# A change to a kernel

A Trainium2 kernel in raw Bass. Each change is traced through the code before it is run; then its result is given, and at the end why.

## The inputs

From the reference program:

~~~python
kernel_name = 'mk_vit_tower_cls_d2_tok_img1024_r4_52c7d8'
~~~

The reference program's inputs, by name, type and shape:

~~~text
x: float32 [16, 3, 96, 96]
cls_tok: float32 [1, 1, 256]
L0_tok_W_lin: float32 [256, 768]
L0_tok_b_lin: float32 [256]
L0_tok_class_token: float32 [1, 1, 256]
L0_tok_position_embeddings: float32 [1, 37, 256]
L0_attn_Wq: float32 [256, 1024]
L0_attn_Wk: float32 [256, 1024]
L0_attn_Wv: float32 [256, 1024]
L0_attn_Wg: float32 [256, 1024]
L0_attn_Wa: float32 [256, 16]
L0_attn_ba: float32 [16]
L0_attn_Wo: float32 [1024, 256]
L0_attn_gn_w: float32 [1024]
L0_attn_gn_b: float32 [1024]
L0_ffn_w_q: float32 [256, 512]
L0_ffn_w_k: float32 [256, 512]
L0_ffn_w_gate: float32 [256, 64]
L0_ffn_value_experts: float32 [8, 8, 256, 64]
L0_ffn_output_experts: float32 [8, 8, 64, 256]
L1_attn_key: float32 [512, 2, 256]
L1_attn_value: float32 [512, 2, 256]
L1_attn_mag_q: float32 []
L1_attn_dir_q: float32 [256, 256]
L1_attn_A_q: float32 [8, 256]
L1_attn_B_q: float32 [256, 8]
L1_attn_bias_q: float32 [256]
L1_attn_mag_v: float32 []
L1_attn_dir_v: float32 [256, 256]
L1_attn_A_v: float32 [8, 256]
L1_attn_B_v: float32 [256, 8]
L1_attn_bias_v: float32 [256]
L1_attn_k_w: float32 [256, 256]
L1_attn_k_b: float32 [256]
L1_attn_out_w: float32 [256, 256]
L1_attn_out_b: float32 [256]
L1_ffn_choice_w: float32 [8, 256]
L1_ffn_w1: float32 [8, 256, 512]
L1_ffn_w2: float32 [8, 512, 256]
~~~

## The kernel

This version passes the check below. Parts that the changes do not touch are left out, as marked.

~~~python
from contextlib import ExitStack
import numpy as np
import concourse.bass as bass
from concourse import mybir
F32 = mybir.dt.float32
F32R = mybir.dt.float32r
BF16 = mybir.dt.bfloat16
I32 = mybir.dt.int32
ALU = mybir.AluOpType
ACT = mybir.ActivationFunctionType
AXX = mybir.AxisListType.X
B, S, D = 16, 38, 256
T = B * S
HB, HT = B // 2, T // 2
NP = 36
KC = D // 128
FC0 = 6
GMAX = 114
H0, C0 = 16, 8
# ... lines 20 to 25 stand in the diff
RING = 4
RAW, SPLIT, PIECE = 3, 5, 1024
NX = 20500
NACT = 4 * T
EPS = 1e-5
VEC = dict(b_lin=(0, 2), cls=(2, 2), class_tok=(4, 2), bias_q=(6, 2), k_b=(8, 2), out_b=(10, 2),
           gn_w=(12, 8), gn_b=(20, 8), mag_q=(28, 1), mag_v=(29, 1), even=(30, 1), odd=(31, 1))
NVEC = 32
CST = dict(ident=(0, 128), mean=(128, 128), ones=(256, 128), gn_block=(384, 128), after=(512, 128),
           neg_upto=(640, 128), pos_of=(768, S), image_of=(806, 6 * B), iota=(902, CAP), desc=(911, E0),
           position=(919, S))
# ... lines 37 to 40 left out
def psum_order():
    out = []
    add = lambda reader, *name: out.append((name, reader))
    halves = (0, 1)
    def norm(n):
        for hf in halves:
            add("dve", "mean", n, hf)
        for hf in halves:
            add("act", "var", n, hf)
    for hf in halves:
        for mc in range(KC):
# ... lines 52 to 75 left out
        for kc in range(KC):
# ... lines 77 to 89 left out
        for hf in halves:
# ... lines 91 to 95 left out
    for hf in halves:
# ... lines 97 to 100 left out
    for c in range(-1, C1):
# ... lines 102 to 114 left out
        if c < C1 - 1:
            for hf in halves:
                add("dve", "pv1", c + 1, hf)
        if c < C1 - 2:
            if c >= 0:
                project1(c + 2)
            for e in range(2):
# ... lines 122 to 141 stand in the diff
    norm(3)
    add("dve", "route")
    for g2 in range(3):
# ... lines 145 to 149 left out
    for hf in halves:
# ... lines 151 to 159 left out
    for hf in halves:
        for mc in range(KC):
# ... lines 162 to 182 left out
PIECES = pieces()
# ... lines 184 to 186 left out
SPLITS1 = {-1: {2: (16,), 6: (17,)}, 0: {1: (18,), 3: (19,), 5: (20,), 7: (21,)},
           1: {0: (22,), 1: (23,), 3: (24,), 5: (25,), 7: (26,)}, 2: {0: (27,), 2: (28,), 4: (29,)}, 3: {}}
MASKS = 11
def build(nc, io):
    with ExitStack() as ctx:
        def sem(name):
            return ctx.enter_context(nc.semaphore(name))
        def sb(name, shape, dt=F32):
            return ctx.enter_context(nc.sbuf_tensor(name, shape, dt))
        h = sb("h", [128, KC, T])
        hn = sb("hn", [128, KC, T])
        hn_hi = sb("hn_hi", [128, KC, T], F32R)
        hn_lo = sb("hn_lo", [128, KC, T], F32R)
# ... lines 200 to 207 stand in the diff
        vec = sb("vec", [128, NVEC])
        rows = sb("rows", [128, 16 + 256])
        tokadd = sb("tokadd", [128, KC, S])
        eps_col = sb("eps_col", [128, 1])
        one_col = sb("one_col", [128, 1])
        ln_one = sb("ln_one", [128, 1])
        after = sb("after", [128, 128], F32R)
        kb_even_odd = sb("kb_even_odd", [128, 2, KC])
# ... lines 216 to 220 left out
        ident = cst[:, 0:128]
        def const(name):
            o, n = CST[name]
            return cst[:, o:o + n]
        def constb(name):
            o, n = CSB[name]
            return csb[:, o:o + n]
        def col(name, i=0):
            o = VEC[name][0] + i
            return vec[:, o:o + 1]
# ... lines 231 to 242 left out
        cut = Cut(small_w)
        wgate1 = cut(128, "p (k n) -> p k n", k=KC)
        wa0 = cut(32, "p (k n) -> p k n", k=KC)
        dora_w = [cut(512, "p (k n) -> p k n", k=KC) for _ in range(2)]
        wk2, wout2 = (cut(512, "p (k n) -> p k n", k=KC) for _ in range(2))
        choice3 = cut(16, "p (k n) -> p k n", k=KC)
        cut = Cut(region_x)
# ... lines 250 to 253 left out
        cut = Cut(region_x)
# ... lines 255 to 271 left out
        junk = gsq[:, 0:D]
        assert cut.at <= NX
        fro = sb("fro", [128, 16])
        cut = Cut(region_x)
        q1, k1 = ([cut(T) for _ in range(2)] for _ in range(2))
        prob1 = [by_group(cut(1216)) for _ in range(2)]
# ... lines 278 to 284 stand in the diff
        onehot_t = cut(T // 2, dt=BF16)
# ... lines 286 to 298 stand in the diff
        pwork = cut(6 * E3, "p (g n) -> p g n", g=6)
        psum3 = cut(6, "p (g n) -> p g n", g=6)
        pspread = cut(6 * 128, "p (g n) -> p g n", g=6)
        pt = cut(2 * GMAX)
# ... lines 303 to 314 left out
        before = cut(S * S, "p (a b) -> p a b", a=S)
# ... lines 316 to 332 left out
        tiles_filled = sem("tiles_filled")
        act_evac = sem("act_evac")
        dve_evac = sem("dve_evac")
# ... lines 336 to 357 left out
        wo_mms = sem("wo_mms")
        wo_added = sem("wo_added")
        onehot_done = sem("onehot_done")
# ... lines 361 to 374 stand in the diff
        probs_done = sem("probs_done")
        spread_done = sem("spread_done")
        rank_done = sem("rank_done")
# ... lines 378 to 384 left out
        before_set = sem("before_set")
        def filled(*name):
            return TILE_NO[name] + 1
        def evacuated(*name):
            return READ_NO[name][1]
        def bank(*name):
            return ring[TILE_NO[name] % RING]
# ... lines 392 to 401 left out
        def part1(parts, i):
            if i < 2:
                return parts[i][0:GMAX, :]
            return parts[2][0:76, 152 * (i - 2):152 * (i - 1)]
# ... lines 406 to 409 left out
        def _(sp):
# ... lines 411 to 427 left out
            for m in range(2 * E3):
                if m == 0:
                    sp.wait_ge(wo_added, 2)
                elif 3 <= m < 6:
                    sp.wait_ge(lo_done, max(n for n in range(len(PIECES)) if n % RAW == m - 3) + 1)
# ... lines 433 to 443 left out
        def _(pe):
            mm = nc.tensor.matmul
            next_tile = [0]
            def open_tile(*name):
                n = next_tile[0]
                assert PSUM_TILES[n][0] == name, (PSUM_TILES[n], name)
                next_tile[0] += 1
                if n >= RING:
                    before_it, reader = PSUM_TILES[n - RING]
                    if reader == "act":
                        pe.wait_ge(act_evac, evacuated(*before_it))
                    else:
                        pe.wait_ge(dve_evac, evacuated(*before_it))
                return ring[n % RING]
# ... lines 458 to 481 left out
            def project(name, w, rhs, n_out=1):
                p = open_tile(*name)
                for kc in range(KC):
                    last = mm(p[:, 0:rhs.shape[2]], w[:, kc, :], rhs[:, kc, :],
                              start=(kc == 0), stop=(kc == KC - 1))
                last.then_inc(tiles_filled, 1)
# ... lines 488 to 491 left out
                    p = open_tile("tok", hf, mc)
# ... lines 493 to 535 left out
            for c in range(C0 + 3):
                if c < C0:
                    if c % 4 == 0:
                        w = piece("v0", c // 4)
                        for gi, (t0, r) in enumerate(GRP):
                            p = open_tile("v0", c // 4, gi)
                            for kc in range(KC):
                                tok = (slice(None), kc, slice(t0, t0 + r))
# ... lines 544 to 562 left out
                if c == C0 + 2:
                    pe.wait_ge(loaded["lora"], 16)
                    for w in range(2):
                        for kc in range(KC):
                            p = open_tile("dora", w, kc)
                            mm(p[:, 0:D], lora[:, (2 * w) * D + kc * 128:(2 * w) * D + (kc + 1) * 128],
                               lora[:, (2 * w + 1) * D:(2 * w + 2) * D], start=True, stop=True).then_inc(tiles_filled, 1)
                if c >= 3:
                    wo(c - 3)
                if 1 <= c <= C0:
# ... lines 573 to 575 left out
                    for hf in range(2):
                        p = open_tile("pv0", l, hf)
                        for par in range(2):
                            for gi, (t0, r) in enumerate(GRP):
                                if t0 // HT == hf:
# ... lines 581 to 583 left out
                                    hd = 128 * (l % 4) + 64 * par
# ... lines 585 to 599 left out
                if 1 <= c <= C0:
                    pe.wait_ge(gsq_read, c)
                    p = open_tile("gn", c - 1)
                    mm(p[:, 0:32], const("gn_block"), gsum, start=True, stop=True).then_inc(tiles_filled, 1)
            norm(1)
            pe.wait_ge(dora_sq, 4)
            p = open_tile("fro")
            mm(p[:, 0:4], const("ones"), fro[:, 0:4], start=True, stop=True).then_inc(tiles_filled, 1)
# ... lines 608 to 623 left out
            def score1(c, i):
                pe.wait_ge(act_evac, evacuated("k1", c, 1))
# ... lines 626 to 631 left out
                mm(p[0:r, 0:n], constb("ident")[0:r, 0:r], neg[0:r, 0:n], start=True, stop=True)
                for x, (t0, r) in enumerate(groups):
                    last = mm(p[0:r, x * r:(x + 1) * r], q1[c % 2][64 * par:64 * par + 64, t0:t0 + r],
                              k1[c % 2][64 * par:64 * par + 64, t0:t0 + r], start=False, stop=True,
                              skip_group_check=True)
                last.then_inc(tiles_filled, 1)
# ... lines 638 to 646 stand in the diff
                    for hf in range(2):
                        last = three(acc[mc][hf][:, 0:HT], w, (act_hi, act_lo), (slice(None), slice(at, at + 128)),
                                     (slice(None), slice(o + hf * HT, o + (hf + 1) * HT)),
                                     i == 0, i == E0 * C1 - 1)
                last.then_inc(expert_mms, 1)
# ... lines 652 to 661 left out
            def choose(j):
                if j < E0 * C1:
                    c, e = j // E0, j % E0
                    sel = constb("select")[0:64, (e * C1 + c) * 128:(e * C1 + c + 1) * 128]
                    for hf in range(2):
                        p = open_tile("sel", j, hf)
                        mm(p[:, 0:HT], sel, onehot_t[0:64, hf * HT:(hf + 1) * HT],
                           start=True, stop=True).then_inc(tiles_filled, 1)
            def weights_transposed(c):
                pe.wait_ge(prob1_done, 4 * c + 4)
# ... lines 672 to 685 left out
            def weighted_values(c):
                pe.wait_ge(dve_evac, evacuated("vt1", c, 1))
                pe.wait_ge(act_evac, evacuated("pt1", c, 2))
                for hf in range(2):
                    p = open_tile("pv1", c, hf)
# ... lines 691 to 712 left out
            pe.wait_ge(act_evac, evacuated("onehot_t", 1))
# ... lines 714 to 739 left out
                        value(E0 * (c + 2) + e)
            norm(2)
# ... lines 742 to 799 stand in the diff
                            o2t[:, :, hf * HT:(hf + 1) * HT])
            norm(3)
            pe.wait_ge(loaded["choice"], 16)
            p = open_tile("route")
# ... lines 804 to 831 left out
            pe.wait_ge(act_evac, evacuated("x_tok", 2))
# ... lines 833 to 852 left out
            for e in range(E3 + 1):
# ... lines 854 to 864 left out
                if e >= 1:
                    m = 2 * e - 1
                    pe.wait_ge(mlp_loaded[m % 6], 16 * (m // 6 + 1))
                    pe.wait_ge(act_evac, evacuated("hid", e - 1, 1))
# ... lines 869 to 895 left out
        def _(act):
            stepped = [0]
            A = nc.scalar.activation
# ... lines 899 to 922 left out
            def split(n):
                act.wait_ge(piece_loaded[n % RAW], 16 * (n // RAW + 1))
                if n >= SPLIT:
                    s, v = last_use(n - SPLIT)
                    act.wait_ge(s, v)
                width = PIECES[n][1]
                A(w_hi[:, n % SPLIT, 0:width], raw[:, n % RAW, 0:width], ACT.Copy).then_inc(hi_done, 1)
# ... lines 930 to 955 left out
            for c in range(C0 + 2):
                if c < C0:
                    for i in range(4):
# ... lines 959 to 962 left out
                        A(tanh_qk[i], bank(name, c, hf)[:, 0:HT], ACT.Tanh, scale=0.5).then_inc(tanh_done, 1)
                    for i in range(3):
# ... lines 965 to 968 left out
                        A(decay[i][0:r, :], bank("decay", c, i)[0:r, 0:4 * r], ACT.Exp).then_inc(act_evac, 1)
                if 1 <= c <= C0:
                    for hf in range(2):
# ... lines 972 to 974 left out
                        A(osb[(c - 1) % 2][:, hf * HT:(hf + 1) * HT], bank("pv0", c - 1, hf)[:, 0:HT],
                          ACT.Copy).then_inc(act_evac, 1)
                    act.wait_ge(act_evac, evacuated("pv0", c - 1, 1))
                    if c >= 2:
                        act.wait_ge(gsq_read, c - 1)
                    A(gsq, osb[(c - 1) % 2], ACT.Square).then_inc(gsq_done, 1)
                for n in SPLITS0[c]:
                    split(n)
                if c < C0:
                    for hf in range(2):
# ... lines 985 to 987 left out
                        A(tanh_g[c % 3][:, hf * HT:(hf + 1) * HT], bank("g0", c, hf)[:, 0:HT], ACT.Tanh,
                          scale=0.5).then_inc(act_evac, 1)
                if c >= 2:
# ... lines 991 to 995 left out
                    A(act_hi[:, o:o + T], osb[l % 2], ACT.Copy).then_inc(og_hi_done, 1)
            act.wait_ge(dve_evac, evacuated("dora", 1, 1))
            for w in range(2):
                for kc in range(KC):
                    A(junk[:, :], dora_w[w][:, kc, :], ACT.Square,
                      accum_out=fro[:, 2 * w + kc:2 * w + kc + 1]).then_inc(dora_sq, 1)
# ... lines 1002 to 1009 left out
            last.then_inc(act_evac, 1)
            def project1(c):
                for name, dst in (("q1", q1), ("k1", k1)):
                    for hf in range(2):
                        act.wait_ge(tiles_filled, filled(name, c, hf))
                        A(dst[c % 2][:, hf * HT:(hf + 1) * HT], bank(name, c, hf)[:, 0:HT],
                          ACT.Copy).then_inc(act_evac, 1)
            def exponential(c, i):
                pr = part1(prob1[c % 2], i)
                act.wait_ge(dve_evac, evacuated("score1", c, i))
                A(pr, pr, ACT.Exp, scale=64 ** -0.5).then_inc(exp1_done, 1)
# ... lines 1021 to 1033 stand in the diff
            for hf in range(2):
                act.wait_ge(tiles_filled, filled("onehot_t", hf))
                A(onehot_t[0:64, hf * HT:(hf + 1) * HT], bank("onehot_t", hf)[0:64, 0:HT],
                  ACT.Copy).then_inc(act_evac, 1)
            for j in range(3):
                choose(j)
            split(15)
            for c in range(-1, C1):
                for e in range(E0):
                    if c < C1 - 1 and e < E0 - 2:
# ... lines 1044 to 1052 stand in the diff
                                act.wait_ge(tiles_filled, filled("pv1", c, 1))
                            act.wait_ge(tiles_filled, filled("pt1", c + 1, i))
                            A(prob1t[i][0:r, :], bank("pt1", c + 1, i)[0:r, 0:4 * r], ACT.Copy).then_inc(act_evac, 1)
                    for n in SPLITS1[c].get(e, ()):
                        split(n)
# ... lines 1058 to 1064 stand in the diff
                if c < C1 - 2:
                    if c >= 0:
                        project1(c + 2)
# ... lines 1068 to 1098 stand in the diff
                last = A(pwork[0:r, a:b, :], pwork[0:r, a:b, :], ACT.Exp)
            last.then_inc(exp3_done, 1)
            for g2 in range(3):
                r = GRP[2 * g2][1]
                act.wait_ge(tiles_filled, filled("x_tok", g2))
                A(x_tok[0:r, 2 * g2:2 * g2 + 2, :], bank("x_tok", g2)[0:r, :].rearrange("p (g n) -> p g n", g=2),
                  ACT.Copy).then_inc(act_evac, 1)
            for hf in range(2):
                act.wait_ge(tiles_filled, filled("scatter_t", hf))
                p = bank("scatter_t", hf)
                A(scatter_t[0:72, hf * HT:(hf + 1) * HT], p[0:72, 0:HT], ACT.Copy).then_inc(act_evac, 1)
            for e in range(E3):
                for f2 in range(2):
# ... lines 1112 to 1115 left out
                    A(hid[e % 2][:, n * f2:n * f2 + n], bank("hid", e, f2)[:, 0:n], ACT.Silu).then_inc(act_evac, 1)
            for b2 in range(8):
                act.wait_ge(tiles_filled, filled("y_tok", b2))
                p = bank("y_tok", b2)
                A(y_tok[0:72, 2 * b2:2 * b2 + 2, :], p[0:72, :].rearrange("p (b n) -> p b n", b=2),
                  ACT.Copy).then_inc(act_evac, 1)
        @block.vector
        def _(dve):
            V = nc.vector
            stepped = [0]
            def settle(ins):
                ins.then_inc(dve_step, 1)
                stepped[0] += 1
                dve.wait_ge(dve_step, stepped[0])
            def norm(n, position_major=False):
                for hf in range(2):
                    dve.wait_ge(tiles_filled, filled("mean", n, hf))
                    p = bank("mean", n, hf)
                    if n:
                        dve.wait_ge(normed, 2 * (n - 1) + hf + 1)
                        dve.wait_ge(squared, 2 * (n - 1) + hf + 1)
# ... lines 1137 to 1142 stand in the diff
                    if position_major:
                        for kc in range(KC):
                            o = hn[:, kc, :].rearrange("p (s b) -> p b s", b=B)[:, hf * HB:(hf + 1) * HB, :]
                            last = V.tensor_tensor(o, images(hc[:, hf, kc]), images(rstd[:, hf]), ALU.mult)
# ... lines 1147 to 1162 left out
            for hf in range(2):
                for mc in range(KC):
                    dve.wait_ge(tiles_filled, filled("tok", hf, mc))
# ... lines 1166 to 1170 left out
            dve.wait_ge(dve_evac, evacuated("tok", 1, KC - 1))
# ... lines 1172 to 1182 left out
            dve.wait_ge(loaded["rows"], 16)
# ... lines 1184 to 1195 left out
            def v_tiles(quad, some=range(6)):
                for gi in some:
                    r = GRP[gi][1]
                    dve.wait_ge(tiles_filled, filled("v0", quad, gi))
                    V.tensor_copy(v0[quad][0:r, gi, :], bank("v0", quad, gi)[0:r, :]).then_inc(dve_evac, 1)
# ... lines 1201 to 1266 left out
            for w in range(2):
                dve.wait_ge(loaded[f"dora{w}"], 16)
                for kc in range(KC):
                    dve.wait_ge(tiles_filled, filled("dora", w, kc))
                    p = bank("dora", w, kc)
                    V.tensor_tensor(dora_w[w][:, kc, :], dora_w[w][:, kc, :], p[:, 0:D], ALU.add).then_inc(dve_evac, 1)
# ... lines 1273 to 1281 left out
            dve.wait_ge(tiles_filled, filled("fro"))
            p = bank("fro")
            V.tensor_copy(fro[:, 10:14], p[:, 0:4]).then_inc(dve_evac, 1)
            dve.wait_ge(dve_evac, evacuated("fro"))
            f2 = fro[:, 10:14].rearrange("p (w k) -> p w k", w=2)
            V.tensor_tensor(fro[:, 4:6], f2[:, :, 0], f2[:, :, 1], ALU.add).then_inc(fro_done, 1)
            dve.wait_ge(act_evac, evacuated("gate1"))
# ... lines 1289 to 1302 left out
            def score1(c, i):
                r, n = (GMAX, 4) if i < 2 else (76, 2)
                dve.wait_ge(tiles_filled, filled("score1", c, i))
                p3 = bank("score1", c, i)[0:r, 0:n * r].rearrange("p (x j) -> p x j", x=n)
                nm = negmax1[0:r, 4 * i:4 * i + n]
# ... lines 1308 to 1310 left out
                V.tensor_tensor(part1(prob1[c % 2], i).rearrange("p (x j) -> p x j", x=n), p3,
                                nm.unsqueeze(2).to_broadcast([r, n, r]), ALU.add).then_inc(dve_evac, 1)
            def weights1(c, i):
# ... lines 1314 to 1320 left out
                V.tensor_tensor(sm, sm, gmax[0:r, g0_:g1_, 2 * c + i % 2], ALU.mult).then_inc(scale1_done, 1)
            def value(j):
                for hf in range(2):
# ... lines 1324 to 1328 left out
                    else:
                        dve.wait_ge(act_evac, evacuated("sel", j, hf))
# ... lines 1331 to 1333 left out
            def values_transposed(c):
                for i, (r, a, b) in enumerate(both):
                    dve.wait_ge(tiles_filled, filled("vt1", c, i))
                    if c:
                        dve.wait_ge(tiles_filled, filled("pv1", c - 1, 1))
                    V.tensor_tensor(vals[0:r, a:b, :].rearrange("p g (h k) -> p g h k", h=2),
                                    bank("vt1", c, i)[0:r, 0:128 * (b - a)].rearrange("p (g h k) -> p g h k", h=2, k=64),
                                    gmax[0:r, a:b, 2 * c:2 * c + 2].unsqueeze(3).to_broadcast([r, b - a, 2, 64]),
                                    ALU.mult).then_inc(dve_evac, 1)
            def low_half(c):
                for hf in range(2):
# ... lines 1345 to 1352 stand in the diff
                i = E0 * c + e
                if i >= 4:
                    dve.wait_ge(expert_mms, i - 3)
# ... lines 1356 to 1365 stand in the diff
            for i in range(4):
                weights1(0, i)
            value(1)
            for c in range(-1, C1):
# ... lines 1370 to 1386 left out
            dve.wait_ge(expert_mms, E0 * C1)
            for hf in range(2):
                for mc in range(KC):
                    hh = h[:, mc, hf * HT:(hf + 1) * HT]
                    last = V.tensor_tensor(hh, hh, acc[mc][hf][:, 0:HT], ALU.add)
                last.then_inc(experts_added, 1)
# ... lines 1393 to 1432 stand in the diff
                    p = bank("out2", hf, mc)
                    hh = h[:, mc, :].rearrange("p (b s) -> p s b", s=S)[:, 19 * hf:19 * hf + 19, :]
                    V.scalar_tensor_tensor(hh, p[:, 0:HT].rearrange("p (s b) -> p s b", b=B), col("out_b", mc), hh,
# ... lines 1436 to 1461 left out
            V.tensor_copy(pt[:, 0:GMAX].rearrange("p (i s) -> p i s", i=3),
                          p[:, 0:S].unsqueeze(1).to_broadcast([128, 3, S])).then_inc(dve_evac, 1)
# ... lines 1464 to 1468 left out
            dve.wait_ge(before_set, 1)
# ... lines 1470 to 1472 left out
            V.tensor_copy(ranks[:, 1:3], ranks[:, 0:1].to_broadcast([128, 2, S])).then_inc(rank_done, 1)
            dve.wait_ge(tiles_filled, filled("rank_t"))
            p = bank("rank_t")
            V.tensor_copy(ptt[0:GMAX, :], p[0:GMAX, 0:256]).then_inc(dve_evac, 1)
# ... lines 1477 to 1502 left out
        def _(pool):
            G = nc.gpsimd
            G.memset(eps_col[:, :], EPS)
            G.memset(one_col[:, :], 1.0).then_inc(consts_set, 1)
# ... lines 1507 to 1509 left out
            G.memset(exponents[:, 2:4], -1.0).then_inc(consts_set, 1)
            pool.wait_ge(consts_set, 2)
            stepped = [0]
            def settle(ins):
                ins.then_inc(pool_step, 1)
                stepped[0] += 1
                pool.wait_ge(pool_step, stepped[0])
            def split(n):
                width = PIECES[n][1]
                pool.wait_ge(hi_done, n + 1)
                G.tensor_tensor(w_lo[:, n % SPLIT, 0:width], raw[:, n % RAW, 0:width],
                                w_hi[:, n % SPLIT, 0:width].bitcast(F32), ALU.subtract).then_inc(lo_done, 1)
# ... lines 1522 to 1543 left out
            for c in range(C0 + 2):
# ... lines 1545 to 1555 left out
                if 1 <= c <= C0:
# ... lines 1557 to 1562 left out
                    G.tensor_scalar(gshift[l % 2], gtmp, half_b[:, l:l + 1], None, ALU.add).then_inc(gscale_done, 1)
            split(14)
            pool.wait_ge(fro_done, 1)
            settle(G.tensor_tensor(fro[:, 6:8], fro[:, 4:6], exponents[:, 0:2], ALU.pow))
            settle(G.tensor_scalar(fro[:, 6:8], fro[:, 6:8], 1e-8, None, ALU.add))
# ... lines 1568 to 1597 stand in the diff
                last = G.tensor_tensor(pspread[0:r, g].rearrange("p (b e) -> p b e", e=E3),
                                       probs[0:r, g, :].unsqueeze(1).to_broadcast([r, B, E3]),
                                       image_of[0:r, g].unsqueeze(2).to_broadcast([r, B, E3]), ALU.mult)
            last.then_inc(spread_done, 1)
            pool.wait_ge(pick_done, 1)
            G.tensor_tensor(pickw[0:GMAX, :].rearrange("p (a c) -> p a c", c=CAP),
                            pick[0:GMAX, :].rearrange("p (a c) -> p a c", c=CAP),
                            ptt[0:GMAX, 0:128].unsqueeze(2).to_broadcast([GMAX, 128, CAP]),
                            ALU.mult).then_inc(pickw_done, 1)
def constants():
# ... lines 1608 to 1624 left out
    put(f, CST, "position", np.tile(np.arange(S), (128, 1)))
# ... lines 1626 to 1632 left out
    put(b, CSB, "same_pos", np.tile(np.where(i[:, None] % 32 // B == np.arange(32)[None] // B, 0, -1e30), (1, 16)))
# ... lines 1634 to 1638 left out
    sel = np.zeros((H1, E0, E0, C1, 2, 64))
    for e in range(E0):
        for hd in range(H1):
# ... lines 1642 to 1647 left out
def part(g, kind, i, j=0):
# ... lines 1649 to 1661 left out
def lay_out(i):
# ... lines 1663 to 1681 left out
    even = (np.arange(128) // HD2 % 2 == 0).astype(np.float32)[:, None]
    put("even", even)
    put("odd", 1 - even)
    rows = np.broadcast_to(np.concatenate([g["L0_attn_ba"], g["L1_attn_bias_v"]])[None], (128, 16 + D))
# ... lines 1686 to 1712 left out
~~~

## The check

Each version is built for the chip and then run in the instruction-level simulator with its race detector on. The run must end, and the outputs must be finite and agree with the reference within bounds. A version can fail by a data race, a semaphore race, a deadlock, NaN or inf, wrong values, a read of memory that it has not written, or a refusal by the build. The simulator fills memory that was never written with NaN and refuses most reads of bytes that still belong to an earlier tile.

## Change 1, to the kernel above

~~~diff
--- before.py
+++ after.py
@@ -20,6 +20,8 @@
 H1, E0, C1 = 8, 8, 4
 H2, HD2 = 16, 16
 SG = ((0, 128), (128, 128), (256, 128), (384, 128), (512, 96))
+QUADS = T // 32
+RUN2 = ((0, 320), (320, 288))
 E3, F3, CAP = 8, 512, S * 2 // 8
 GRP = ((0, 114), (114, 114), (304, 114), (418, 114), (228, 76), (532, 76))
 BY_HALF = (0, 1, 4, 2, 3, 5)
@@ -122,20 +124,19 @@
                 choose(E0 * (c + 2) + e + 1)
                 value(E0 * (c + 2) + e)
     norm(2)
-    for hf in halves:
-        for mc in range(KC):
-            add("act", "q2", hf, mc)
-            add("act", "k2", hf, mc)
+    for mc in range(KC):
+        for run in range(2):
+            add("dve", "q2", mc, run)
+            add("act", "k2", mc, run)
+    for j in range(4):
+        add("dve", "score2", 0, j)
     for sg in range(5):
         add("dve", "v2", sg)
-    for part in range(2):
-        for j in range(4):
-            add("dve", "score2", j, part)
-    for sg in range(5):
-        for qd in range(SG[sg][1] // 32):
-            add("dve", "pv2", sg, qd)
-    for sg in range(5):
-        add("act", "o2t", sg)
+    for j in range(4):
+        add("dve", "score2", 1, j)
+    for mc in range(KC):
+        for qd in range(4):
+            add("dve", "pv2", mc, qd)
     for hf in halves:
         for mc in range(KC):
             add("dve", "out2", hf, mc)
@@ -200,8 +201,8 @@
         raw = sb("raw", [128, RAW, PIECE])
         w_hi = sb("w_hi", [128, SPLIT, PIECE], F32R)
         w_lo = sb("w_lo", [128, SPLIT, PIECE], F32R)
-        act_hi = sb("act_hi", [128, NACT], F32R)
-        act_lo = sb("act_lo", [128, NACT], F32R)
+        act_hl = sb("act_hl", [128, 2, NACT], F32R)
+        act_hi, act_lo = act_hl[:, 0], act_hl[:, 1]
         cst = sb("cst", [128, NCST])
         csb_bits = sb("csb", [128, NCSB], mybir.dt.uint16)
         csb = csb_bits[:, :].bitcast(BF16)
@@ -278,7 +279,8 @@
         prob1t = by_group(cut(1216))
         vals = cut(6 * 128, "p (g n) -> p g n", g=6)
         vt = cut(T)
-        gout_hi, gout_lo = cut(T), cut(T)
+        gout_hl = cut(2 * T, "p (x n) -> p x n", x=2)
+        gout_hi, gout_lo = gout_hl[:, 0], gout_hl[:, 1]
         gate, onehot, ohwork = (cut(6 * 64, "p (g n) -> p g n", g=6) for _ in range(3))
         gmax, ohmax = (cut(48, "p (g n) -> p g n", g=6) for _ in range(2))
         negmax1, sum1 = cut(32), [cut(16) for _ in range(2)]
@@ -286,13 +288,13 @@
         chosen = [cut(T) for _ in range(MASKS)]
         assert cut.at <= NX
         cut = Cut(region_x)
-        q2, keven, kodd, o2t = (cut(KC * T, "p (k n) -> p k n", k=KC) for _ in range(4))
-        v2 = cut(5 * H2 * 17, "p (g h n) -> p g h n", g=5, h=H2)
-        prob2 = [[cut(n) for _ in range(4)] for n in (512, 128)]
-        prob2t = [[cut(n) for _ in range(4)] for n in (512, 128)]
-        o2 = cut(5 * D, "p (g n) -> p g n", g=5)
-        rden2 = cut(5 * H2, "p (g n) -> p g n", g=5)
-        negmax2 = cut(128)
+        q2 = cut(KC * T, "p (k n) -> p k n", k=KC)
+        kpair = cut(KC * QUADS * 64, "p (k q e t) -> p k q e t", k=KC, e=2, t=32)
+        o2t = cut(KC * 640, "p (k n) -> p k n", k=KC)
+        v2 = cut(5 * D, "p (g n) -> p g n", g=5)
+        prob2 = [cut(320) for _ in range(8)]
+        prob2t = [cut(320) for _ in range(8)]
+        negmax2, rden2 = cut(80), cut(80)
         assert cut.at <= NX
         cut = Cut(region_x)
         probs = cut(6 * E3, "p (g n) -> p g n", g=6)
@@ -361,14 +363,16 @@
         exp1_done = sem("exp1_done")
         scale1_done = sem("scale1_done")
         prob1_done = sem("prob1_done")
-        masked_dve = sem("masked_dve")
-        masked_pool = sem("masked_pool")
+        masked = sem("masked")
         expert_mms = sem("expert_mms")
         experts_added = sem("experts_added")
         dora_done = sem("dora_done")
         dora_sq = sem("dora_sq")
         fro_done = sem("fro_done")
         exp2_done = sem("exp2_done")
+        rden2_done = sem("rden2_done")
+        prob2_scaled = sem("prob2_scaled")
+        o2_even_done = sem("o2_even_done")
         prob2t_done = sem("prob2t_done")
         exp3_done = sem("exp3_done")
         shifted3 = sem("shifted3")
@@ -638,9 +642,7 @@
             def through_expert(c, e):
                 w = piece("oexp", c, e // 4)
                 i = E0 * c + e
-                pe.wait_ge(masked_dve, i + 1)
-                if e:
-                    pe.wait_ge(masked_pool, (i + 1) // 2)
+                pe.wait_ge(masked, i + 1)
                 o = T * (i % 4)
                 for mc in range(KC):
                     at = D * (e % 4) + 128 * mc
@@ -742,58 +744,49 @@
             pe.wait_ge(normed, 6)
             pe.wait_ge(dora_done, 1)
             pe.wait_ge(loaded["k2"], 16)
-            for hf in range(2):
-                tok = hn[:, :, hf * HT:(hf + 1) * HT]
-                for mc in range(KC):
-                    project(("q2", hf, mc), dora_w[0][:, :, mc * 128:(mc + 1) * 128], tok)
-                    project(("k2", hf, mc), wk2[:, :, mc * 128:(mc + 1) * 128], tok)
+            for mc in range(KC):
+                for run, (t0, n) in enumerate(RUN2):
+                    tok = hn[:, :, t0:t0 + n]
+                    project(("q2", mc, run), dora_w[0][:, :, mc * 128:(mc + 1) * 128], tok)
+                    project(("k2", mc, run), wk2[:, :, mc * 128:(mc + 1) * 128], tok)
+            def scores2(mc):
+                pe.wait_ge(act_evac, evacuated("k2", mc, 1))
+                pe.wait_ge(dve_evac, evacuated("q2", mc, 1))
+                for j0 in (0, 2):
+                    p = [open_tile("score2", mc, j) for j in (j0, j0 + 1)]
+                    for i in range(2):
+                        mm(p[i][:, 0:320], constb("ident"), constb("same_pos")[:, 0:320], start=True, stop=True)
+                    for quad in range(QUADS):
+                        qd, sg = quad % 4, quad // 4
+                        for i in range(2):
+                            rows2 = slice(32 * (j0 + i), 32 * (j0 + i) + 32)
+                            last = mm(p[i][32 * qd:32 * qd + 32, 64 * sg:64 * sg + 64],
+                                      q2[rows2, mc, 32 * quad:32 * quad + 32],
+                                      kpair[rows2, mc, quad].rearrange("p e t -> p (e t)"),
+                                      start=False, stop=True, skip_group_check=True)
+                    last.then_inc(tiles_filled, 2)
+            scores2(0)
             for sg, (t0, r) in enumerate(SG):
                 p = open_tile("v2", sg)
                 for kc in range(KC):
                     last = mm(p[0:r, 0:D], hn[:, kc, t0:t0 + r], dora_w[1][:, kc, :],
                               start=(kc == 0), stop=(kc == KC - 1))
                 last.then_inc(tiles_filled, 1)
-            pe.wait_ge(act_evac, evacuated("k2", 1, KC - 1))
-            for part in range(2):
-                rows2, groups2 = (128, range(4)) if part == 0 else (96, range(4, 5))
-                n = 128 * len(groups2)
+            scores2(1)
+            pe.wait_ge(dve_evac, evacuated("v2", 4))
+            for mc in range(KC):
+                p = [open_tile("pv2", mc, qd) for qd in range(4)]
                 for j in range(4):
-                    p = open_tile("score2", j, part)
-                    mm(p[0:rows2, 0:n], constb("ident")[0:rows2, 0:rows2], constb("same_pos")[0:rows2, 0:n],
-                       start=True, stop=True)
-                    for sg in groups2:
-                        for qd in range(SG[sg][1] // 32):
-                            t0 = SG[sg][0] + 32 * qd
-                            for x in range(4):
-                                k = kodd if x % 2 else keven
-                                o = 128 * (sg % 4) + 32 * x
-                                last = mm(p[32 * qd:32 * qd + 32, o:o + 32],
-                                          q2[32 * j:32 * j + 32, x // 2, t0:t0 + 32],
-                                          k[32 * j:32 * j + 32, x // 2, t0:t0 + 32],
-                                          start=False, stop=True, skip_group_check=True)
-                    last.then_inc(tiles_filled, 1)
-            pe.wait_ge(dve_evac, evacuated("v2", 4))
-            for sg in range(5):
-                part = sg // 4
-                pe.wait_ge(prob2t_done, 4 * part + 4)
-                for qd in range(SG[sg][1] // 32):
-                    p = open_tile("pv2", sg, qd)
-                    rows2 = slice(32 * qd, 32 * qd + 32)
-                    for hd in range(H2):
-                        j, x = hd % 8 // 2, 2 * (hd // 8) + hd % 2
-                        o = 128 * (sg % 4) + 32 * x
-                        last = mm(p[rows2, hd * 17:hd * 17 + 17], prob2t[part][j][rows2, o:o + 32],
-                                  v2[rows2, sg, hd, :], start=True, stop=True)
-                    last.then_inc(tiles_filled, 1)
-            for sg, (t0, r) in enumerate(SG):
-                pe.wait_ge(dve_evac, evacuated("pv2", sg, r // 32 - 1))
-                p = open_tile("o2t", sg)
-                for kc in range(KC):
-                    last = nc.tensor.transpose(p[:, kc * r:(kc + 1) * r], o2[0:r, sg, kc * 128:(kc + 1) * 128],
-                                               ident[0:r, 0:r])
-                last.then_inc(tiles_filled, 1)
+                    pe.wait_ge(prob2t_done, 4 * mc + j + 1)
+                    for quad in range(QUADS):
+                        qd, sg = quad % 4, quad // 4
+                        rows2 = slice(32 * qd, 32 * qd + 32)
+                        last = mm(p[qd][32 * j:32 * j + 32, 64 * sg:64 * sg + 64],
+                                  v2[rows2, sg, 128 * mc + 32 * j:128 * mc + 32 * j + 32],
+                                  prob2t[4 * mc + j][rows2, 64 * sg:64 * sg + 64], start=True, stop=True)
+                last.then_inc(tiles_filled, 4)
             pe.wait_ge(loaded["out2"], 16)
-            pe.wait_ge(act_evac, evacuated("o2t", 4))
+            pe.wait_ge(dve_evac, evacuated("pv2", 1, 3))
             for hf in range(2):
                 for mc in range(KC):
                     project(("out2", hf, mc), wout2[:, :, mc * 128:(mc + 1) * 128],
@@ -1021,13 +1014,18 @@
             def choose(j):
                 if j < E0 * C1:
                     if j >= MASKS:
-                        act.wait_ge(masked_dve, j - MASKS + 1)
-                        if j > MASKS:
-                            act.wait_ge(masked_pool, (j - MASKS + 1) // 2)
+                        act.wait_ge(masked, j - MASKS + 1)
                     for hf in range(2):
                         act.wait_ge(tiles_filled, filled("sel", j, hf))
                         A(chosen[j % MASKS][:, hf * HT:(hf + 1) * HT], bank("sel", j, hf)[:, 0:HT],
                           ACT.Copy).then_inc(act_evac, 1)
+            def weight1(c, i):
+                r, n = (GMAX, 4) if i < 2 else (76, 2)
+                act.wait_ge(scale1_done, 4 * c + i + 1)
+                p3 = part1(prob1[c % 2], i).rearrange("p (x j) -> p x j", x=n)
+                for x in range(n):
+                    last = A(p3[:, x], p3[:, x], ACT.Copy, scale=sum1[c % 2][0:r, 4 * i + x:4 * i + x + 1])
+                last.then_inc(prob1_done, 1)
             project1(0)
             for i in range(4):
                 exponential(0, i)
@@ -1044,9 +1042,13 @@
                         choose(E0 * (c + 1) + e + 3)
                     if 0 <= c < C1 - 1 and e < 4:
                         exponential(c + 1, e)
+                    if c < 0 and e < 4 or 0 <= c < C1 - 1 and 3 <= e < 6:
+                        weight1(c + 1, e if c < 0 else e - 3)
                     if c < C1 - 1 and e == 6:
                         if c < 0:
                             project1(1)
+                        else:
+                            weight1(c + 1, 3)
                         for i in range(3):
                             r = GMAX if i < 2 else 76
                             if c >= 0:
@@ -1058,7 +1060,7 @@
                 if c < C1 - 1:
                     for hf in range(2):
                         if c >= 0:
-                            act.wait_ge(masked_dve, E0 * (c + 1))
+                            act.wait_ge(masked, E0 * (c + 1))
                         act.wait_ge(tiles_filled, filled("pv1", c + 1, hf))
                         A(gout_hi[:, hf * HT:(hf + 1) * HT].bitcast(F32R), bank("pv1", c + 1, hf)[:, 0:HT],
                           ACT.Copy).then_inc(gout_hi_done, 1)
@@ -1068,31 +1070,25 @@
                     for e in range(2):
                         choose(E0 * (c + 2) + e + 1)
             norm(2)
-            act.wait_ge(dora_done, 1)
-            for hf in range(2):
-                t0 = hf * HT
-                for mc in range(KC):
-                    act.wait_ge(tiles_filled, filled("q2", hf, mc))
-                    p = bank("q2", hf, mc)
-                    A(q2[:, mc, t0:t0 + HT], p[:, 0:HT], ACT.Identity, bias=col("bias_q", mc),
-                      scale=fro[:, 8:9]).then_inc(act_evac, 1)
-                    act.wait_ge(tiles_filled, filled("k2", hf, mc))
-                    p = bank("k2", hf, mc)
-                    A(keven[:, mc, t0:t0 + HT], p[:, 0:HT], ACT.Identity, bias=kb_even_odd[:, 0, mc:mc + 1],
+            for mc in range(KC):
+                for run, (t0, n) in enumerate(RUN2):
+                    act.wait_ge(tiles_filled, filled("k2", mc, run))
+                    p = bank("k2", mc, run)[:, 0:n].rearrange("p (q t) -> p q t", t=32)
+                    quads = slice(t0 // 32, (t0 + n) // 32)
+                    A(kpair[:, mc, quads, 0, :], p, ACT.Identity, bias=kb_even_odd[:, 0, mc:mc + 1],
                       scale=col("even"))
-                    A(kodd[:, mc, t0:t0 + HT], p[:, 0:HT], ACT.Identity, bias=kb_even_odd[:, 1, mc:mc + 1],
+                    A(kpair[:, mc, quads, 1, :], p, ACT.Identity, bias=kb_even_odd[:, 1, mc:mc + 1],
                       scale=col("odd")).then_inc(act_evac, 1)
-            for part in range(2):
-                rows2, n = (128, 512) if part == 0 else (96, 128)
-                for j in range(4):
-                    act.wait_ge(dve_evac, evacuated("score2", j, part))
-                    pr = prob2[part][j][0:rows2, 0:n]
-                    A(pr, pr, ACT.Exp, scale=HD2 ** -0.5).then_inc(exp2_done, 1)
-            for sg, (t0, r) in enumerate(SG):
-                act.wait_ge(tiles_filled, filled("o2t", sg))
-                p = bank("o2t", sg)
-                A(o2t[:, :, t0:t0 + r], p[:, 0:2 * r].rearrange("p (k i) -> p k i", k=KC),
-                  ACT.Copy).then_inc(act_evac, 1)
+            for i in range(8):
+                act.wait_ge(dve_evac, evacuated("score2", i // 4, i % 4))
+                A(prob2[i], prob2[i], ACT.Exp, scale=HD2 ** -0.5).then_inc(exp2_done, 1)
+            for mc in range(KC):
+                for qd in range(4):
+                    n = 5 if qd < 3 else 4
+                    act.wait_ge(tiles_filled, filled("pv2", mc, qd))
+                    p = bank("pv2", mc, qd)[:, 0:64 * n].rearrange("p (g e t) -> p g e t", e=2, t=32)
+                    o = o2t[:, mc, :].rearrange("p (g q t) -> p g q t", q=4, t=32)[:, 0:n, qd, :]
+                    A(o, p[:, :, 0, :], ACT.Copy, scale=col("even")).then_inc(o2_even_done, 1)
             norm(3)
             act.wait_ge(shifted3, 1)
             for r, a, b in ((GMAX, 0, 4), (76, 4, 6)):
@@ -1137,6 +1133,10 @@
                     V.tensor_tensor(hc[:, hf], h[:, :, hf * HT:(hf + 1) * HT],
                                     p[:, 0:HT].unsqueeze(1).to_broadcast([128, KC, HT]),
                                     ALU.subtract).then_inc(dve_evac, 1)
+                if n == 2:
+                    V.tensor_tensor(before, const("position").unsqueeze(2).to_broadcast([128, S, S]),
+                                    const("position").unsqueeze(1).to_broadcast([128, S, S]),
+                                    ALU.is_gt).then_inc(before_set, 1)
                 for hf in range(2):
                     dve.wait_ge(rstd_done, 2 * n + hf + 1)
                     dve.wait_ge(dve_evac, evacuated("mean", n, hf))
@@ -1345,8 +1345,7 @@
                     half = slice(hf * HT, (hf + 1) * HT)
                     dve.wait_ge(gout_hi_done, 2 * c + hf + 1)
                     if c:
-                        dve.wait_ge(masked_dve, E0 * c)
-                        dve.wait_ge(masked_pool, E0 // 2 * c)
+                        dve.wait_ge(masked, E0 * c)
                     V.tensor_tensor(gout_lo[:, half], bank("pv1", c, hf)[:, 0:HT], gout_hi[:, half],
                                     ALU.subtract).then_inc(dve_evac, 1)
             def mask(c, e):
@@ -1356,10 +1355,8 @@
                 o = T * (i % 4)
                 dve.wait_ge(dve_evac, evacuated("pv1", c, 1))
                 dve.wait_ge(act_evac, evacuated("sel", i, 1))
-                last = V.tensor_tensor(act_hi[:, o:o + T], gout_hi, chosen[i % MASKS], ALU.mult)
-                if e % 2 == 0:
-                    last = V.tensor_tensor(act_lo[:, o:o + T], gout_lo, chosen[i % MASKS], ALU.mult)
-                last.then_inc(masked_dve, 1)
+                V.tensor_tensor(act_hl[:, :, o:o + T], gout_hl, chosen[i % MASKS].unsqueeze(1).to_broadcast([128, 2, T]),
+                                ALU.mult).then_inc(masked, 1)
             for i in range(4):
                 score1(0, i)
             value(0)
@@ -1393,40 +1390,45 @@
             dve.wait_ge(experts_added, 2)
             norm(2, position_major=True)
             dve.wait_ge(dora_done, 1)
-            dve.wait_ge(tiles_filled, filled("q2", 0, 0))
-            V.memset(v2[:, :, :, 16:17], 1.0)
-            for sg, (t0, r) in enumerate(SG):
-                dve.wait_ge(tiles_filled, filled("v2", sg))
-                p = bank("v2", sg)
-                V.scalar_tensor_tensor(v2[0:r, sg, :, 0:16], p[0:r, 0:D].rearrange("p (h n) -> p h n", h=H2),
-                                       fro[0:r, 9:10], rows[0:r, 16:16 + D].rearrange("p (h n) -> p h n", h=H2),
-                                       ALU.mult, ALU.add).then_inc(dve_evac, 1)
-            for part in range(2):
-                rows2, n = (128, 512) if part == 0 else (96, 128)
-                for j in range(4):
-                    dve.wait_ge(tiles_filled, filled("score2", j, part))
-                    p = bank("score2", j, part)
-                    p3 = p[0:rows2, 0:n].rearrange("p (x j) -> p x j", j=32)
-                    nm = negmax2[0:rows2, 16 * j + 64 * part:16 * j + 64 * part + n // 32]
-                    settle(V.tensor_reduce(nm, p3, AXX, ALU.max, negate=True))
-                    V.tensor_tensor(prob2[part][j][0:rows2, 0:n].rearrange("p (x j) -> p x j", j=32), p3,
-                                    nm.unsqueeze(2).to_broadcast([rows2, n // 32, 32]), ALU.add).then_inc(dve_evac, 1)
-                for j in range(4):
-                    dve.wait_ge(exp2_done, 4 * part + j + 1)
-                    V.transpose(prob2t[part][j][0:rows2, 0:n], prob2[part][j][0:rows2, 0:n]).then_inc(prob2t_done, 1)
-            V.tensor_tensor(before, const("position").unsqueeze(2).to_broadcast([128, S, S]),
-                            const("position").unsqueeze(1).to_broadcast([128, S, S]),
-                            ALU.is_gt).then_inc(before_set, 1)
-            for sg in range(5):
-                for qd in range(SG[sg][1] // 32):
-                    dve.wait_ge(tiles_filled, filled("pv2", sg, qd))
-                    p = bank("pv2", sg, qd)
-                    rows2 = slice(32 * qd, 32 * qd + 32)
-                    p3 = p[rows2, 0:H2 * 17].rearrange("p (h n) -> p h n", n=17)
-                    settle(V.reciprocal(rden2[rows2, sg, :], p3[:, :, 16]))
-                    V.tensor_tensor(o2[rows2, sg, :].rearrange("p (h n) -> p h n", h=H2), p3[:, :, 0:16],
-                                    rden2[rows2, sg, :].unsqueeze(2).to_broadcast([32, H2, 16]),
-                                    ALU.mult).then_inc(dve_evac, 1)
+            for mc in range(KC):
+                for run, (t0, n) in enumerate(RUN2):
+                    dve.wait_ge(tiles_filled, filled("q2", mc, run))
+                    V.tensor_scalar(q2[:, mc, t0:t0 + n], bank("q2", mc, run)[:, 0:n], fro[:, 8:9],
+                                    col("bias_q", mc), ALU.mult, ALU.add).then_inc(dve_evac, 1)
+            def shift2(i):
+                dve.wait_ge(tiles_filled, filled("score2", i // 4, i % 4))
+                p3 = bank("score2", i // 4, i % 4)[:, 0:320].rearrange("p (x j) -> p x j", j=32)
+                nm = negmax2[:, 10 * i:10 * i + 10]
+                settle(V.tensor_reduce(nm, p3, AXX, ALU.max, negate=True))
+                V.tensor_tensor(prob2[i].rearrange("p (x j) -> p x j", j=32), p3,
+                                nm.unsqueeze(2).to_broadcast([128, 10, 32]), ALU.add).then_inc(dve_evac, 1)
+            def sums2(i):
+                dve.wait_ge(exp2_done, i + 1)
+                rd = rden2[:, 10 * i:10 * i + 10]
+                settle(V.tensor_reduce(rd, prob2[i].rearrange("p (x j) -> p x j", j=32), AXX, ALU.add))
+                V.reciprocal(rd, rd).then_inc(rden2_done, 1)
+            def turn2(i):
+                dve.wait_ge(prob2_scaled, i + 1)
+                V.transpose(prob2t[i], prob2[i]).then_inc(prob2t_done, 1)
+            for i in range(8 + 3):
+                if i < 8:
+                    shift2(i)
+                if i == 3:
+                    for sg, (t0, r) in enumerate(SG):
+                        dve.wait_ge(tiles_filled, filled("v2", sg))
+                        V.scalar_tensor_tensor(v2[0:r, sg, :], bank("v2", sg)[0:r, 0:D], fro[0:r, 9:10],
+                                               rows[0:r, 16:16 + D], ALU.mult, ALU.add).then_inc(dve_evac, 1)
+                if 1 <= i < 9:
+                    sums2(i - 1)
+                if i >= 3:
+                    turn2(i - 3)
+            for mc in range(KC):
+                for qd in range(4):
+                    n = 5 if qd < 3 else 4
+                    dve.wait_ge(o2_even_done, 4 * mc + qd + 1)
+                    p = bank("pv2", mc, qd)[:, 0:64 * n].rearrange("p (g e t) -> p g e t", e=2, t=32)
+                    o = o2t[:, mc, :].rearrange("p (g q t) -> p g q t", q=4, t=32)[:, 0:n, qd, :]
+                    V.scalar_tensor_tensor(o, p[:, :, 1, :], col("odd"), o, ALU.mult, ALU.add).then_inc(dve_evac, 1)
             for hf in range(2):
                 for mc in range(KC):
                     dve.wait_ge(tiles_filled, filled("out2", hf, mc))
@@ -1568,30 +1570,13 @@
             settle(G.tensor_tensor(fro[:, 6:8], fro[:, 6:8], exponents[:, 2:4], ALU.pow))
             mags = vec[:, VEC["mag_q"][0]:VEC["mag_q"][0] + 2]
             G.tensor_tensor(fro[:, 8:10], fro[:, 6:8], mags, ALU.mult).then_inc(dora_done, 1)
-            def weight1(c):
-                for i in range(4):
-                    r, n = (GMAX, 4) if i < 2 else (76, 2)
-                    pool.wait_ge(scale1_done, 4 * c + i + 1)
-                    p3 = part1(prob1[c % 2], i).rearrange("p (x j) -> p x j", x=n)
-                    G.tensor_tensor(p3, p3, sum1[c % 2][0:r, 4 * i:4 * i + n].unsqueeze(2).to_broadcast([r, n, r]),
-                                    ALU.mult).then_inc(prob1_done, 1)
-            weight1(0)
-            split(15)
-            for c in range(-1, C1):
-                for e in range(E0):
-                    if c >= 0 and e % 2:
-                        i = E0 * c + e
-                        if i >= 4:
-                            pool.wait_ge(expert_mms, i - 3)
-                        o = T * (i % 4)
-                        pool.wait_ge(dve_evac, evacuated("pv1", c, 1))
-                        pool.wait_ge(act_evac, evacuated("sel", i, 1))
-                        G.tensor_tensor(act_lo[:, o:o + T], gout_lo, chosen[i % MASKS],
-                                        ALU.mult).then_inc(masked_pool, 1)
-                    for n in SPLITS1[c].get(e, ()):
-                        split(n)
-                    if 0 <= c < C1 - 1 and e == 5:
-                        weight1(c + 1)
+            for n in range(15, len(PIECES)):
+                split(n)
+            for i in range(8):
+                pool.wait_ge(rden2_done, i + 1)
+                p3 = prob2[i].rearrange("p (x j) -> p x j", j=32)
+                G.tensor_tensor(p3, p3, rden2[:, 10 * i:10 * i + 10].unsqueeze(2).to_broadcast([128, 10, 32]),
+                                ALU.mult).then_inc(prob2_scaled, 1)
             pool.wait_ge(probs_done, 1)
             image_of = const("image_of").rearrange("p (g b) -> p g b", g=6)
             for r, g in ((GRP[g][1], g) for g in range(6)):
~~~

### Trace

1. The hunks in order.
- Constants: `QUADS` = 608/32 = 19, and `RUN2` = (0,320), (320,288).
- `psum_order`: q2/k2 by (mc, run), score2 by (mc, j) on both sides of v2, pv2 by (mc, qd) read by dve; o2t tiles go.
- `act_hl` and `gout_hl` join the hi and lo buffers.
- region_x layout two: `kpair`, `o2t` 640 wide, `v2` without the ones column, eight `prob2` and `prob2t`, `negmax2`, `rden2`.
- Semaphores: `masked` replaces two; `rden2_done`, `prob2_scaled`, `o2_even_done` are new.
- PE: `through_expert` wait, projections, `scores2`, pv2 four tiles at once.
- ACT: `choose` waits, `weight1`, k2, exp, even half of o2t.
- DVE: `before` moves into norm(2), one-instruction mask, q2, `shift2/sums2/turn2`, odd half.
- Pool: splits in a run, then scaling of `prob2`.

2. Tile order. PE opens q2,k2 for (0,0),(0,1),(1,0),(1,1), then score2 0 j in pairs, five v2, score2 1 j, then pv2. That is the list. DVE evacuates four q2, score2 0..3, v2 at `i == 3` after `shift2(3)`, score2 4..7, eight pv2: again list order. ACT evacuates only four k2. Counts agree.

3. Could the ring of 4 deadlock? Score2 (0,0),(0,1) need q2 and k2 (1,0); (0,2),(0,3) need those of (1,1). Neither evacuation depends on scores. v2 0 needs `shift2(0)`, and v2 4 needs DVE's v2 0. Before v2, DVE passes `sums2(0)` and `sums2(1)`, which need ACT exps 1 and 2, fed by earlier shifts. At i=3 v2 precedes `sums2(2)` and `turn2(0)`. Score2 (1,0) needs v2 1, and (1,3) needs v2 4. `turn2(4)` at i=7 needs Pool's fifth scaling and so `sums2(4)`, done at i=5. The last trip, i=10, runs `turn2(7)` after `sums2(7)` at i=8. The first pv2 group needs score2 (1,0..3) evacuated; the second needs all of pv2 0, which DVE reaches after its loop without PE. No cycle.

4. `last.then_inc(tiles_filled, 2)` and `4`. For a pair n, n+1, waiters want n+1 and n+2; the value jumps from n to n+2. Four pv2 tiles jump by 4. The last matmul belongs to only one bank, so are the other banks complete? The Trainium skill's TensorE page says matmuls start and complete in program order, so the last increment covers them. The overview lists compute semaphores as stepping by 1, while `then_inc` takes an amount. No printed line says whether a larger step is refused; this remains a small build risk.

5. Row tiles in one bank. Scores use rows `32*(j0+i)` into `p[i]`, so after the identity matmul each bank sees one row tile. pv2 uses rows 32*qd into `p[qd]`, again one row tile per bank, column tile j. The identity matmul with start=True sets all four quadrants over columns 0:320, and later matmuls add with start=False. In pv2 start=True clears bits only, and nothing accumulates, as the PSUM page describes for bits versus data.

6. Score contents. For quad 18: qd=2, sg=4, columns 256:320. Partitions 96:128 there receive only `same_pos`, 0 or -1e30. Row maximum 0, so exp and sum are finite. `kpair[rows2, mc, quad]` is 2×32 = 64 columns; ACT writes quads 0:10 and 10:19, matching 320/32 and 288/32. The even and odd masks are folded in as before.

7. pv2 contents. `prob2` holds query on partition 32qd+t and key in column 64sg+32e+k. The 32×32 transpose gives key on partition, query in column. `v2[rows2, sg, 128mc+32j..]` as stationary gives channels on 32j..32j+31. Even heads are channels 0..15 of each 32, selected by `even` on e=0; odd heads by `odd` on e=1. Softmax normalisation by `rden2` comes before the transpose, so the ones column is not needed. For qd=3, n=4 and sg 0..3 are written: no unwritten PSUM read. v2 rows 96:128 of sg 4 are never read. o2t column is 128g+32q+t, the token; columns 608:640 are neither written nor read by out2.

8. Ordering of the new chain. DVE increments `dve_evac`, ACT exponentiates, DVE waits `exp2_done`, settles the sum, takes the reciprocal, Pool waits `rden2_done`, DVE waits `prob2_scaled`, PE waits `prob2t_done`. Pool touches SBUF only. o2t: ACT writes even channels and increments `o2_even_done`; DVE waits for it before reading bank and o. This also keeps two readers off one bank, and DVE's evacuation covers ACT's read.

9. ACT no longer waits `dora_done` before k2. It waits `filled("k2", ...)`, and PE waited `dora_done` first. q2 uses two fp32 pointer scalars on DVE, which waits `dora_done`, a legal pair.

10. Masks. Output `act_hl[:, :, o:o+T]` is [128,2,608], with `gout_hl` and the broadcast matching. WAR on the slot: i=4 waits `expert_mms` 1, i=31 waits 28. `choose(11)` waits `masked` 1, the reader of slot 0. ACT's gout_hi rewrite waits 8(c+1), all masks of c. Both Pool waits left together with Pool's writes.

11. `weight1` on ACT. Four increments of `prob1_done` per c, last at i=3, and PE wants 4c+4. At c=-1, weights1(0,·) on DVE precedes `value(1)`, so ACT's waits at e=0..3 can be met. For c>=0 ACT waits at e=3..6, before the pt1 copies at e=6. Could DVE reach weights1(c+1,0) only after something ACT does later? ACT has chosen through 8(c+1)+6 at e=3, so masks and nearby values are supplied. DVE's exact place is left out at 1370 to 1386; the printed part shows no cycle. Copy with a pointer scale is a ScalarE affine: the page gives scale as immediate or per-partition pointer.

12. Pool's `split(n)` for 15..len(PIECES)-1. It waits `hi_done`; ACT splits 15, then 16..29 by `SPLITS1`, each after the PE's last use. Thirty pieces match the passing schedule. During these splits Pool has no other duty holding ACT, since `weight1` and the mask writes left it.

13. region_x. Layout two: q2 to 1216, kpair 3648, o2t 4928, v2 6208, prob2 8768, prob2t 11328, scalars 11488, below NX. Layout one is dead: DVE has waited `expert_mms` 32 before norm(2), and the other writers follow `normed` 6.

14. Moving `before` to norm(2): does layout two overwrite it? It is 1444 wide in layout three, its offset following omitted lines 303 to 314. In the old place it coexisted with o2t, v2, prob2t, o2 up to 12832, so it lay in a low gap or above 12832. Above, it is clear of 11488. The low gaps would be overwritten by q2, kpair or prob2. The offset is left out, so no fault is shown; this is a residual risk.

15. No printed line gives a certain fault. The riskiest new access is DVE's odd-half update of o2t and its PSUM bank, closed by `dve.wait_ge(o2_even_done, 4 * mc + qd + 1)`. Remaining doubts are the offset of `before`, the ACT placement against hidden DVE lines, and increments above 1. The forecast is a pass.

Verdict before the run: it passes the check (chance of passing: 82 in 100).

### Result

The version passed the check. It also gave the right result on a Trainium2 chip.

## Why change 1 passed

A near version deadlocked:

~~~text
DeadlockException: Deadlock detected!
simulate(): machine quiescent with 36 timeline(s) still parked — deadlock:
  core 0 I-130: parked on SemWait { wait: SyncWait { sync_type: semaphore, id: 129, ant_name: Some("tiles_filled"), wait_mode: sem_ge_imm, wait_value: Some(406), wait_reg: None }, receive_overhead_ns: 0 }
  core 0 I-2912: parked on SemWait { wait: SyncWait { sync_type: semaphore, id: 131, ant_name: Some("dve_evac"), wait_mode: sem_ge_imm, wait_value: Some(210), wait_reg: None }, receive_overhead_ns: 12 }
[cut]
~~~

From that version to this one:

~~~diff
--- before.py
+++ after.py
@@ -1573,4 +1573,9 @@
             for n in range(15, len(PIECES)):
                 split(n)
+            for i in range(8):
+                pool.wait_ge(rden2_done, i + 1)
+                p3 = prob2[i].rearrange("p (x j) -> p x j", j=32)
+                G.tensor_tensor(p3, p3, rden2[:, 10 * i:10 * i + 10].unsqueeze(2).to_broadcast([128, 10, 32]),
+                                ALU.mult).then_inc(prob2_scaled, 1)
             pool.wait_ge(probs_done, 1)
             image_of = const("image_of").rearrange("p (g b) -> p g b", g=6)
~~~

The new softmax scaling is a chain over three engines, and it could most easily break at the handover from Pool to DVE. DVE forms the reciprocal and increments `rden2_done`. Pool waits for it, scales `prob2[i]` and ends with `.then_inc(prob2_scaled, 1)`. DVE's `turn2` waits `prob2_scaled, i + 1` before transposing and incrementing `prob2t_done`. The deciding rule comes from the code: every count waited for needs an increment that can be reached. Pool's eight trips supply all eight. Pool reaches them after its weight splits and before `probs_done`, so nothing later is needed.

The near version lacks exactly those five Pool lines. DVE completes `shift2(3)`, the five v2 tiles and `sums2(2)`, then stops in `turn2(0)` on `prob2_scaled` 1. `shift2(4)` never runs, so score2 (1, 0) is never evacuated. PE's opening of pv2 (0, 0) and ACT's fifth exponential both need that evacuation. The parked wait on `dve_evac` 210 is likely one of them, and the `tiles_filled` 406 wait is likely downstream. The printed part of the message names neither instruction and does not show the `prob2_scaled` wait.

This version passed in the simulator and gave the right result on the chip. The near version is not run on a chip.

The trace in hindsight. Steps 3 and 8 decided it: they follow shift, exponential, sum, Pool scaling and turn in order. The ring dependencies, the 11488 total and the semaphore values in step 10 recount correctly. Step 10 miscounts in "Both Pool waits": the diff removes three waits on `masked_pool`, in `through_expert`, `choose` and `low_half`. All three go together with Pool's mask writes, so nothing is left unordered.

Step 14 is false in "above 12832": `negmax2`, 128 wide, is dead when the old code writes `before`, so the bound is 12704, still above 11488.

Step 14 rests on the left-out offset of `before`, and step 11 on left-out DVE lines. The pass settles both for this version, and the build and chip run settle step 4's doubt about increments of 2 and 4.

To carry over. When a change routes a stage through another engine, count that engine's increments against every wait of the consumer, and check that it reaches them before any wait that depends on the consumer's later work.
